# A change to a kernel

A Trainium2 kernel in raw Bass. Each change is traced through the code before it is run; then its result is given, and at the end why.

## The kernel

This version passes the check below. Parts that the changes do not touch are left out, as marked.

~~~python
from contextlib import ExitStack
import numpy as np
import concourse.bass as bass
from concourse import mybir
ALU = mybir.AluOpType
ACT = mybir.ActivationFunctionType
AX = mybir.AxisListType
F32 = mybir.dt.float32
F32R = mybir.dt.float32r
BF16 = mybir.dt.bfloat16
P = 128
LAYERS = 3
HEADS = 4
EPS = 1e-8
LEAK = 0.2
COL_BQ, COL_BK, COL_GAMMA, COL_BETA, COL_BFF, COL_BT = 0, 1, 2, 3, 4, 5
HEAD_OF_SLOT = [0, 2, 1, 3]
ISSUE_ORDER = [0, 2, 1, 3]
def build_program(nc, x_t, ctx_t, ctx_n, w_align, w_qkvf, columns, bv_row, identity, out_t):
    batches, D, S = x_t.shape
    T_CTX = ctx_n.shape[1]
    DT = D // P
    ST = S // P
    DH = D // HEADS
    ROUNDS = batches // 2
    CTX_PAD = T_CTX + T_CTX % 2
    VH = DH + 1
    assert D == 2 * P and S == 2 * P and DH == 64 and batches % 2 == 0 and T_CTX < P
    CHAINS = range(2)
    with ExitStack() as ctx:
        def sb(name, shape, dt=F32):
            return ctx.enter_context(nc.sbuf_tensor(name, shape, dt))
        def sb2(name, shape, dt=F32):
            return [sb(f"{name}_{c}", shape, dt) for c in "ab"]
        def sem(name):
            return ctx.enter_context(nc.semaphore(name))
        def sem2(name):
            return [sem(f"{name}_{c}") for c in "ab"]
# ... lines 39 to 41 left out
        w_hi = sb("w_hi", [P, LAYERS, 4, DT, D], F32R)
        w_lo = sb("w_lo", [P, LAYERS, 4, DT, D], F32R)
        wk0 = sb("wk0", [P, DT, D])
        cols = sb("cols", [P, 6, LAYERS, DT])
        bq_scaled = sb("bq_scaled", [P, LAYERS, DT])
        ident = sb("ident", [P, P])
        ident_bf = sb("ident_bf", [P, P], BF16)
        ones_f = sb("ones_f", [P, P])
        ones_r = sb("ones_r", [P, P], F32R)
        half = sb("half", [P, ST])
        bv = sb("bv", [P, LAYERS, D])
        bv_hi = sb("bv_hi", [P, LAYERS, D], F32R)
        bv_split = sb("bv_split", [P, LAYERS, D], F32R)
        xt = sb2("xt", [P, DT, S])
        xt_hi = sb2("xt_hi", [P, DT, S], F32R)
        xt_lo = sb2("xt_lo", [P, DT, S], F32R)
        ct = sb2("ct", [P, DT, CTX_PAD])
# ... lines 59 to 62 left out
        c_keep = sb2("c_keep", [P, 1])
        align_nmax = sb2("align_nmax", [P, ST])
        align_sum = sb2("align_sum", [P, ST])
        align_rsum = sb2("align_rsum", [P, ST])
        align_e = sb2("align_e", [P, ST, T_CTX])
        align_p = sb2("align_p", [P, ST, T_CTX])
        align_pt = sb2("align_pt", [P, S])
        cw = sb2("cw", [P, D])
        th = sb2("th", [P, DT, S])
        enc_t = sb2("enc_t", [P, DT, S])
        enc_hi = sb2("enc_hi", [P, DT, S], F32R)
        enc_lo = sb2("enc_lo", [P, DT, S], F32R)
        enc_n = sb2("enc_n", [P, ST, D])
        enc_sum = sb2("enc_sum", [P, ST])
        keep_q = sb2("keep_q", [P, ST])
        keep_k = sb2("keep_k", [P, ST])
        keep_bf = sb2("keep_bf", [P, ST], BF16)
        keep_row = sb2("keep_row", [P, S])
        any_keep = sb2("any_keep", [P, 1])
        none_keep = sb2("none_keep", [P, 1])
        keep_v = sb2("keep_v", [P, ST])
        qt = sb2("qt", [P, DT, S])
        kt_raw = sb2("kt_raw", [P, DT, S])
        kt = sb2("kt", [P, DT, S])
        v = sb2("v", [P, ST, HEADS, VH])
        nmax = sb2("nmax", [P, ST, HEADS])
        prob = sb2("prob", [P, ST, HEADS, S])
        prob_t = sb2("prob_t", [P, HEADS, ST, S])
        rsum = sb2("rsum", [P, ST, HEADS])
        rscale = sb2("rscale", [P, ST, HEADS])
        att = sb2("att", [P, ST, D])
        res = sb2("res", [P, ST, D])
        bn = sb2("bn", [P, ST, 6])
        mv = sb2("mv", [P, ST, 2])
        var = sb2("var", [P, ST])
        std = sb2("std", [P, ST])
        std_eps = sb2("std_eps", [P, ST])
        rstd = sb2("rstd", [P, ST])
        z = sb2("z", [P, ST, D])
        ln_t = sb2("ln_t", [P, DT, S])
        ln_hi = sb2("ln_hi", [P, DT, S], F32R)
        ln_lo = sb2("ln_lo", [P, DT, S], F32R)
        ff = sb2("ff", [P, DT, S])
        ffl = sb2("ffl", [P, DT, S])
        ps = [ctx.enter_context(nc.psum_tensor(f"ps_{c}", [P, 4, 512], F32)) for c in "ab"]
        const_in = sem("const_in")
        w_in = [sem(f"w_in_{n}") for n in range(2)]
        wk0_in = sem("wk0_in")
        w_split = sem("w_split")
        const_rd = sem("const_rd")
        bias_rd = sem("bias_rd")
        pad_rd = sem("pad_rd")
# ... lines 115 to 142 stand in the diff
        BANK_AL_X = [0, 3]
# ... lines 144 to 166 stand in the diff
                    alone(tail(A, 0, it_a))
                else:
                    attention(B, 1, it_b, tail(A, 0, it_a))
                attention(A, 1, it_a, *([] if first else [tail(B, 1, it_b)]))
                if first:
                    alone(tail(A, 1, it_a))
                else:
                    attention(B, 2, it_b, tail(A, 1, it_a))
                attention(A, 2, it_a, *([align(B, it_a)] if first else [tail(B, 2, it_b), align(B, it_a)]))
                attention(B, 0, it_a, *([tail(A, 2, it_a)] if last else [tail(A, 2, it_a), align(A, it_a + 1)]))
# ... lines 177 to 186 left out
        W_LOADS = 1 + LAYERS
        @block.sync
        def _(sp):
            def load(c, b):
                sp.dma_start(xt[c][:], x_t[b].rearrange("(k p) s -> p k s", p=P)).then_inc(batch_in[c], 16)
                sp.dma_start(ct[c][:, :, 0:T_CTX], ctx_t[b].rearrange("(k p) s -> p k s", p=P)).then_inc(batch_in[c], 16)
                sp.dma_start(cn[c][0:T_CTX, :], ctx_n[b]).then_inc(batch_in[c], 16)
            sp.dma_start(cols[:], columns).then_inc(const_in, 16)
            sp.dma_start(ident[:], identity).then_inc(const_in, 16)
            sp.dma_start(bv[0:1], bv_row).then_inc(const_in, 16)
            sp.dma_start(bv[32:33], bv_row).then_inc(const_in, 16)
            sp.dma_start(stage_w[:, 0], w_align.rearrange("(k p) n -> p k n", p=P)).then_inc(w_in[0], 16)
            for c in CHAINS:
                load(c, c)
            n = 1
            for l in range(LAYERS):
                for pair in range(2):
                    if n >= 2:
                        sp.wait_ge(w_split, 2 * (n - 1))
                    sp.dma_start(stage_w[:, n % 2].rearrange("p (w k) n -> p w k n", w=2),
                                 w_qkvf[l, 2 * pair:2 * pair + 2].rearrange("w (k p) n -> p w k n", p=P)).then_inc(w_in[n % 2], 16)
                    n += 1
# ... lines 209 to 216 stand in the diff
                sp.dma_start(out_t[it * 2 + c].rearrange("(k p) s -> p k s", p=P), enc_t[c][:]).then_inc(out_sent[c], 16)
            with sp.Fori(0, ROUNDS - 1) as it:
                for c in CHAINS:
                    next_batch(c, it)
                    store(c, it)
            for c in CHAINS:
                store(c, ROUNDS - 1)
            for c in CHAINS:
                sp.wait_ge(out_sent[c], 16 * ROUNDS)
        @block.tensor
        def _(pe):
            def three(out, a_hi, a_lo, b_hi, b_lo, first, last):
# ... lines 229 to 239 stand in the diff
                pe.wait_ge(att_rd[c], nth(it, 0, 0, ST))
                for s in range(ST):
                    for k in range(DT):
                        mm = pe.matmul(ps[c][:, BANK_AL_SCORES, s * P:s * P + T_CTX], xt[c][:, k, s * P:(s + 1) * P],
                                       ct[c][:, k, 0:T_CTX], start=k == 0, stop=k == DT - 1)
                mm.then_inc(al_sc_mm[c], 1)
                pe.wait_ge(ct_split[c], 2 * it + 2)
                for k in range(DT):
                    mm = three(ps[c][0:T_CTX, BANK_AL_CW, 0:D], ct_hi[c][:, k, 0:T_CTX], ct_lo[c][:, k, 0:T_CTX],
                               wa_hi[:, DT + k, :], wa_lo[:, DT + k, :], k == 0, k == DT - 1)
                mm.then_inc(al_cw_mm[c], 1)
            def align_turn(c, it, l):
                pe.wait_ge(al_p_rd[c], it + 1)
                for s in range(ST):
                    mm = pe.transpose(ps[c][0:T_CTX, BANK_AL_SCORES, s * P:(s + 1) * P], align_p[c][:, s, :], ident[:])
                mm.then_inc(al_pt_mm[c], 1)
            def align_out(c, it, l):
                pe.wait_ge(x_split[c], 2 * it + 2)
                pe.wait_ge(lnt_rd[c], nth(it, 0, 0))
                pe.wait_ge(u_rd[c], nth(it, 0, 0))
                for m in range(DT):
                    for k in range(DT):
                        three(ps[c][:, BANK_AL_X[m], 0:S], wa_hi[:, k, m * P:(m + 1) * P], wa_lo[:, k, m * P:(m + 1) * P],
                              xt_hi[c][:, k, :], xt_lo[c][:, k, :], k == 0, False)
                pe.wait_ge(al_pt_rd[c], it + 1)
                pe.wait_ge(cw_rd[c], it + 1)
# ... lines 266 to 272 stand in the diff
                else:
                    pe.wait_ge(att_rd[c], nth(it, l, 0, ST))
                for s in range(ST):
# ... lines 276 to 336 stand in the diff
                    mm.then_inc(pt_mm[c], 1)
            def turn_a(c, it, l):
                turn(c, it, l, (0, 1))
            def turn_b(c, it, l):
# ... lines 341 to 347 stand in the diff
                        h = HEAD_OF_SLOT[j]
                        if s == 0:
                            pe.wait_ge((pta_rd, ptd_rd)[j % 2][c], nth(it, l, j // 2 + 1, 2))
                        for b, (t, n) in enumerate(blocks):
                            mm = pe.matmul(ps[c][:, BANK_MIX + s, h * VH:(h + 1) * VH], prob_t[c][0:n, j, b, s * P:(s + 1) * P],
                                           v[c][0:n, b, h, :], start=b == 0, stop=b == len(blocks) - 1)
                    mm.then_inc(av_mm[c], 1)
            def norm(c, it, l):
                for s in range(ST):
                    pe.wait_ge(z_rd[c], nth(it, l, s + 1, ST))
                    for m in range(DT):
                        mm = pe.transpose(bank2(c, BANK_ZT)[:, m, s * P:(s + 1) * P], z[c][:, s, m * P:(m + 1) * P], ident[:])
                mm.then_inc(zt_mm[c], 1)
# ... lines 361 to 369 stand in the diff
            pe.wait_ge(bias_rd, 3)
            pe.wait_ge(w_split, 2 * (1 + 2 * LAYERS))
            pe.wait_ge(wk0_in, 16)
            run_steps(pe.Fori, lambda name, c, it, l: steps[name](c, it, l) if name in steps else None)
        @block.scalar
        def _(act):
            def col(kind, l, m):
                return cols[:, kind, l, m:m + 1]
            def align_scores(c, it, l):
                act.wait_ge(al_max_rd[c], it + 1)
                for s in range(ST):
                    act.activation(align_e[c][:, s, :], ps[c][:, BANK_AL_SCORES, s * P:s * P + T_CTX], ACT.Exp,
                                   bias=align_nmax[c][:, s:s + 1], accum_out=align_sum[c][:, s:s + 1]).then_inc(al_e_rd[c], 1)
                act.wait_ge(al_cw_mm[c], it + 1)
                act.activation(cw[c][0:T_CTX, :], ps[c][0:T_CTX, BANK_AL_CW, 0:D], ACT.Copy).then_inc(cw_rd[c], 1)
            def align_out(c, it, l):
                for m in range(DT):
                    act.wait_ge(al_x_mm[c], DT * it + m + 1)
# ... lines 388 to 422 stand in the diff
                act.activation(prob_t[c][0:n, j, 0:nb, :], bank2(c, BANK_OF_TURN[j])[0:n, 0:nb, :], ACT.Copy).then_inc(pta_rd[c], 1)
            def turn_a(c, it, l):
                turn(c, it, l, 0)
            def turn_b(c, it, l):
                turn(c, it, l, 2)
            def norm(c, it, l):
                act.wait_ge(zt_mm[c], nth(it, l))
                for m in range(DT):
                    ins = act.activation(ln_t[c][:, m, :], bank2(c, BANK_ZT)[:, m, :], ACT.Identity, bias=col(COL_BETA, l, m),
                                         scale=col(COL_GAMMA, l, m))
                ins.then_inc(lnt_rd[c], 1)
            def enc_high(c, it, l):
                act.wait_ge(enc_rd[c], nth(it, l))
                act.activation(enc_hi[c][:], enc_t[c][:], ACT.Copy).then_inc(enchi_rd[c], 1)
            def encode(c, it, l):
                if l < LAYERS - 1:
                    enc_high(c, it, l + 1)
            def align_split(c, it, l):
                act.wait_ge(batch_in[c], it * 48 + 48)
# ... lines 442 to 453 stand in the diff
        @block.gpsimd
        def _(pool):
            def mix(c, it, l):
                pool.wait_ge(var_rd[c], nth(it, l, 2, ST))
                pool.tensor_tensor(std[c][:], var[c][:], half[:], ALU.pow).then_inc(std_rd[c], 1)
# ... lines 459 to 470 stand in the diff
            def encode(c, it, l):
                last = l == LAYERS - 1
                pool.wait_ge(ffl_rd[c], nth(it, l))
                pool.tensor_tensor(enc_t[c][:], ffl[c][:], ln_t[c][:], ALU.add).then_inc(final_rd[c] if last else enc_rd[c], 1)
                if not last:
                    enc_low(c, it, l + 1)
            def align_out(c, it, l):
                pool.wait_ge(th_rd[c], it + 1)
                pool.wait_ge(out_sent[c], 16 * it)
# ... lines 480 to 486 stand in the diff
            dve.memset(ones_f[:], 1.0).then_inc(bias_rd, 1)
            dve.memset(half[:], 0.5).then_inc(const_rd, 1)
            for c in CHAINS:
                dve.memset(ct_hi[c][:].bitcast(F32), 0.0).then_inc(pad_rd, 1)
                dve.memset(ct_lo[c][:].bitcast(F32), 0.0).then_inc(pad_rd, 1)
            dve.memset(bv_split[:].bitcast(F32), 0.0).then_inc(pad_rd, 1)
            dve.wait_ge(const_in, 64)
            dve.tensor_copy(ident_bf[:], ident[:]).then_inc(const_rd, 1)
            dve.tensor_scalar(bq_scaled[:], cols[:, COL_BQ], float(DH) ** -0.5, None, ALU.mult).then_inc(const_rd, 1)
            dve.wait_ge(bias_rd, 1)
            dve.tensor_copy(ones_r[:], ones_f[:]).then_inc(const_rd, 1)
            dve.tensor_copy(bv_hi[32:33], bv[32:33]).then_inc(pad_rd, 1)
            dve.wait_ge(pad_rd, 6)
            dve.tensor_copy(bv_split[0:1], bv[0:1]).then_inc(bias_rd, 1)
            dve.tensor_tensor(bv_split[32:33], bv[32:33], bv_hi[32:33].bitcast(F32), ALU.subtract).then_inc(bias_rd, 1)
            dests = [(wa_hi[:], wa_lo[:])]
            for l in range(LAYERS):
                for pair in range(2):
                    dests.append(tuple(w[:, l, 2 * pair:2 * pair + 2].rearrange("p w k n -> p (w k) n") for w in (w_hi, w_lo)))
            for n, (hi, lo) in enumerate(dests):
                dve.wait_ge(w_in[n % 2], 16 * (n // 2 + 1))
                dve.tensor_copy(hi, stage_w[:, n % 2]).then_inc(w_split, 1)
                dve.wait_ge(w_split, 2 * n + 1)
                dve.tensor_tensor(lo, stage_w[:, n % 2], hi.bitcast(F32), ALU.subtract).then_inc(w_split, 1)
# ... lines 511 to 517 stand in the diff
                dve.tensor_tensor(ct_lo[c][:, :, 0:T_CTX], ct[c][:, :, 0:T_CTX], ct_hi[c][:, :, 0:T_CTX].bitcast(F32),
                                  ALU.subtract).then_inc(ct_split[c], 1)
                dve.wait_ge(csum_rd[c], it + 1)
                dve.tensor_scalar(c_keep[c][0:T_CTX], c_sum[c][0:T_CTX], 0.0, None, ALU.not_equal).then_inc(ckeep_rd[c], 1)
            def align_scores(c, it, l):
                dve.wait_ge(al_sc_mm[c], it + 1)
                dve.tensor_reduce(align_nmax[c][:], ps[c][:, BANK_AL_SCORES, 0:S].rearrange("p (s t) -> p s t", s=ST)[:, :, 0:T_CTX], AX.X,
                                  ALU.max, negate=True).then_inc(al_max_rd[c], 1)
                dve.wait_ge(al_e_rd[c], 2 * it + 2)
                dve.reciprocal(align_rsum[c][:], align_sum[c][:]).then_inc(al_rs_rd[c], 1)
                dve.wait_ge(al_rs_rd[c], it + 1)
                dve.tensor_tensor(align_p[c][:], align_e[c][:], align_rsum[c][:].unsqueeze(2).broadcast_to([P, ST, T_CTX]),
                                  ALU.mult).then_inc(al_p_rd[c], 1)
# ... lines 531 to 570 stand in the diff
                dve.tensor_copy(prob_t[c][0:n, j, 0:nb, :], bank2(c, BANK_OF_TURN[j])[0:n, 0:nb, :]).then_inc(ptd_rd[c], 1)
            def turn_a(c, it, l):
                turn(c, it, l, 1)
            def turn_b(c, it, l):
                turn(c, it, l, 3)
            def mix(c, it, l):
                att_h = att[c][:].rearrange("p s (h d) -> p s h d", h=HEADS)
                def scale_mix(s):
                    o = ps[c][:, BANK_MIX + s, 0:HEADS * VH].rearrange("p (h d) -> p h d", h=HEADS)
                    dve.wait_ge(av_mm[c], nth(it, l, s + 1, ST))
                    dve.reciprocal(rsum[c][:, s], o[:, :, DH]).then_inc(rsum_rd[c], 1)
                    dve.wait_ge(rsum_rd[c], nth(it, l, s + 1, ST))
                    dve.tensor_scalar(rscale[c][:, s], rsum[c][:, s], keep_q[c][:, s:s + 1], None, ALU.mult).then_inc(rscale_rd[c], 1)
                    dve.wait_ge(rscale_rd[c], nth(it, l, s + 1, ST))
                    dve.tensor_tensor(att_h[:, s], o[:, :, 0:DH], rscale[c][:, s].unsqueeze(2).broadcast_to([P, HEADS, DH]),
                                      ALU.mult).then_inc(att_rd[c], 1)
                def add_input(s):
                    dve.wait_ge(att_rd[c], nth(it, l, s + 1, ST))
                    dve.tensor_tensor(res[c][:, s, :], att[c][:, s, :], enc_n[c][:, s, :], ALU.add).then_inc(res_rd[c], 1)
# ... lines 590 to 592 left out
                def variance(s):
                    dve.wait_ge(mv_rd[c], nth(it, l, s + 1, ST))
                    dve.tensor_scalar(var[c][:, s:s + 1], mv[c][:, s, 1:2], D / (D - 1.0), None, ALU.mult).then_inc(var_rd[c], 1)
# ... lines 596 to 607 left out
            def center(c, it, l):
                dve.wait_ge(std_rd[c], nth(it, l))
                dve.tensor_scalar(std_eps[c][:], std[c][:], EPS, None, ALU.add).then_inc(stde_rd[c], 1)
                dve.wait_ge(stde_rd[c], nth(it, l))
                dve.reciprocal(rstd[c][:], std_eps[c][:]).then_inc(rstd_rd[c], 1)
                dve.wait_ge(rstd_rd[c], nth(it, l))
                for s in range(ST):
                    dve.tensor_scalar(z[c][:, s, :], res[c][:, s, :], mv[c][:, s, 0:1], rstd[c][:, s:s + 1], ALU.subtract,
                                      ALU.mult).then_inc(z_rd[c], 1)
            def norm(c, it, l):
                dve.wait_ge(lnt_rd[c], nth(it, l))
                dve.tensor_copy(ln_hi[c][:], ln_t[c][:]).then_inc(lnhi_rd[c], 1)
                dve.wait_ge(lnhi_rd[c], nth(it, l))
                dve.tensor_tensor(ln_lo[c][:], ln_t[c][:], ln_hi[c][:].bitcast(F32), ALU.subtract).then_inc(lnlo_rd[c], 1)
            def leak(c, it, l):
# ... lines 623 to 629 stand in the diff
    n, layers, d = vectors.shape
    return np.ascontiguousarray(vectors.reshape(n, layers, d // P, P).transpose(3, 0, 1, 2))
def kernel(**inputs):
    import concourse.bacc as bacc
    from concourse.bass_utils import run_bass_kernel_spmd
    a = {k: np.asarray(x) for k, x in inputs.items()}
    bt = a["L0_xattn_trans_b"]
    arrays = {
        "x_t": np.ascontiguousarray(a["x"].transpose(0, 2, 1)),
# ... lines 639 to 642 left out
        "columns": columns_of(np.stack([a["L1_xattn_bq"], a["L1_xattn_bk"], a["L1_xattn_gamma"], a["L1_xattn_beta"],
                                        a["L1_xattn_bff"], np.stack([bt] * LAYERS)])),
# ... lines 645 to 650 left out
    out = nc.dram_tensor("out_t", (b, d, s), F32, kind="ExternalOutput").ap()
    build_program(nc, *aps, out)
    r = run_bass_kernel_spmd(nc, [{f"in_{n}": x for n, x in arrays.items()}], core_ids=[0])
    return np.ascontiguousarray(r.results[0]["out_t"].transpose(0, 2, 1))
~~~

## The check

Each version is built for the chip and then run in the instruction-level simulator with its race detector on. The run must end, and the outputs must be finite and agree with the reference within bounds. A version can fail by a data race, a semaphore race, a deadlock, NaN or inf, wrong values, a read of memory that it has not written, or a refusal by the build. The simulator fills memory that was never written with NaN and refuses most reads of bytes that still belong to an earlier tile.

## Change 1, to the kernel above

~~~diff
--- before.py
+++ after.py
@@ -115,28 +115,34 @@
         batch_in = sem2("batch_in")
         out_sent = sem2("out_sent")
         al_sc_mm, al_cw_mm, al_pt_mm, al_x_mm = (sem2(s) for s in ("al_sc_mm", "al_cw_mm", "al_pt_mm", "al_x_mm"))
-        nat_mm, q_mm, k_mm, row_mm, v_mm = (sem2(s) for s in ("nat_mm", "q_mm", "k_mm", "row_mm", "v_mm"))
+        nat_mm, q_mm, k_mm, row_mm = (sem2(s) for s in ("nat_mm", "q_mm", "k_mm", "row_mm"))
+        va_mm, vb_mm = (sem2(s) for s in ("va_mm", "vb_mm"))
         sc_mm, pt_mm, av_mm, zt_mm, ff_mm = (sem2(s) for s in ("sc_mm", "pt_mm", "av_mm", "zt_mm", "ff_mm"))
         al_e_rd, cw_rd, th_rd = (sem2(s) for s in ("al_e_rd", "cw_rd", "th_rd"))
-        nat_rd, q_rd, kraw_rd, v_rd, p_rd = (sem2(s) for s in ("nat_rd", "q_rd", "kraw_rd", "v_rd", "p_rd"))
+        nat_rd, q_rd, kraw_rd, p_rd = (sem2(s) for s in ("nat_rd", "q_rd", "kraw_rd", "p_rd"))
         pta_rd, lnt_rd, u_rd = (sem2(s) for s in ("pta_rd", "lnt_rd", "u_rd"))
         x_split, ct_split, csum_rd, ckeep_rd = (sem2(s) for s in ("x_split", "ct_split", "csum_rd", "ckeep_rd"))
         al_max_rd, al_rs_rd, al_p_rd, al_pt_rd = (sem2(s) for s in ("al_max_rd", "al_rs_rd", "al_p_rd", "al_pt_rd"))
         keepq_rd, keepk_rd, row_rd, none_rd = (sem2(s) for s in ("keepq_rd", "keepk_rd", "row_rd", "none_rd"))
         keepv_rd, vcol_rd, max_rd, ptd_rd = (sem2(s) for s in ("keepv_rd", "vcol_rd", "max_rd", "ptd_rd"))
         rsum_rd, rscale_rd, att_rd, res_rd, bn_rd = (sem2(s) for s in ("rsum_rd", "rscale_rd", "att_rd", "res_rd", "bn_rd"))
+        va_rd, vb_rd = (sem2(s) for s in ("va_rd", "vb_rd"))
         mv_rd, var_rd, stde_rd, rstd_rd, z_rd = (sem2(s) for s in ("mv_rd", "var_rd", "stde_rd", "rstd_rd", "z_rd"))
         lnhi_rd, ffl_rd, enc_rd, enchi_rd, final_rd = (sem2(s) for s in ("lnhi_rd", "ffl_rd", "enc_rd", "enchi_rd", "final_rd"))
         k_rd, lnlo_rd, enclo_rd = (sem2(s) for s in ("k_rd", "lnlo_rd", "enclo_rd"))
         std_rd = sem2("std_rd")
         def nth(it, l, j=1, per=1):
             return it * (LAYERS * per) + (l * per + j)
+        def nth_vb(it, l):
+            return it * (LAYERS - 1) + l
         def key_blocks(l):
             return [(0, T_CTX)] if l == 0 else [(s * P, P) for s in range(ST)]
         def bank2(c, b):
             return ps[c][:, b].rearrange("p (m s) -> p m s", m=2)
-        BANK_Q, BANK_K, BANK_NATURAL, BANK_ROW = 0, 1, 2, 3
-        BANK_V, BANK_ZT, BANK_FF = 0, 0, 3
+        BANK_Q, BANK_NATURAL, BANK_ROW = 0, 2, 3
+        BANK_K = [[1, 1]] + [[1, 2]] * (LAYERS - 1)
+        BANK_VA, BANK_VB, BANK_ZT = 3, 0, 0
+        BANK_FF = [3, 2]
         BANK_OF_TURN = [1, 2, 0, 3]
         BANK_MIX = 1
         BANK_AL_SCORES, BANK_AL_CW = 1, 2
@@ -144,23 +150,21 @@
         def run_steps(fori, do):
             A, B = 0, 1
             def tail(c, l, it):
-                return [[("center", c, it, l)], [("norm", c, it, l)], [("feed", c, it, l)], [("leak", c, it, l)], [],
-                        [("encode", c, it, l)]]
+                return {1: ["center"], 4: ["norm"], 6: ["feed", "leak"], 8: ["encode"]}, c, l, it
             def align(c, it):
-                return [[("align_split", c, it, 0)], [("align_scores", c, it, 0)], [("align_turn", c, it, 0)], [], [],
-                        [("align_out", c, it, 0)]]
+                return {1: ["align_split"], 4: ["align_scores"], 6: ["align_turn"], 7: ["align_out"]}, c, 0, it
             def attention(c, l, it, *between):
-                for n, names in enumerate((["keys"], ["queries"], ["scores"], ["values"], ["turn_a"], ["turn_b"], ["mix"])):
-                    for name in names:
-                        do(name, c, it, l)
-                    for other in between:
-                        for step in other[n] if n < len(other) else []:
-                            do(*step)
+                head = ["natural", "queries", "keys", "values_a"] if l else ["keys", "values_a", "natural", "queries"]
+                for n, name in enumerate(head + ["scores_a", "scores_b", "values_b", "turn_a", "turn_b", "mix"]):
+                    do(name, c, it, l)
+                    for places, c2, l2, it2 in between:
+                        for other in places.get(n, []):
+                            do(other, c2, it2, l2)
             def alone(*groups):
-                for group in groups:
-                    for part in group:
-                        for step in part:
-                            do(*step)
+                for places, c, l, it in groups:
+                    for n in sorted(places):
+                        for name in places[n]:
+                            do(name, c, it, l)
             def chain_round(it_b, it_a, first, last):
                 attention(A, 0, it_a, *([] if first else [tail(B, 0, it_b)]))
                 if first:
@@ -209,8 +213,8 @@
             sp.dma_start(wk0[:], w_qkvf[0, 1].rearrange("(k p) n -> p k n", p=P)).then_inc(wk0_in, 16)
             def next_batch(c, it):
                 sp.wait_ge(enc_rd[c], nth(it, 0))
-                sp.wait_ge(k_mm[c], nth(it, 0))
-                sp.wait_ge(v_mm[c], nth(it, 0))
+                sp.wait_ge(k_mm[c], nth(it, 0, DT, DT))
+                sp.wait_ge(va_mm[c], nth(it, 0))
                 load(c, (it + 1) * 2 + c)
             def store(c, it):
                 sp.wait_ge(final_rd[c], it + 1)
@@ -229,11 +233,10 @@
                 pe.matmul(out, a_hi, b_hi, start=first, stop=False)
                 pe.matmul(out, a_hi, b_lo, start=False, stop=False)
                 return pe.matmul(out, a_lo, b_hi, start=False, stop=last)
-            def project(out, l, w, hi, lo, blocks=range(DT)):
-                for m in blocks:
-                    for k in range(DT):
-                        mm = three(out[:, m, :], w_hi[:, l, w, k, m * P:(m + 1) * P], w_lo[:, l, w, k, m * P:(m + 1) * P],
-                                   hi[:, k, :], lo[:, k, :], k == 0, k == DT - 1)
+            def project(out, l, w, m, hi, lo):
+                for k in range(DT):
+                    mm = three(out[:, m, :], w_hi[:, l, w, k, m * P:(m + 1) * P], w_lo[:, l, w, k, m * P:(m + 1) * P],
+                               hi[:, k, :], lo[:, k, :], k == 0, k == DT - 1)
                 return mm
             def align_scores(c, it, l):
                 pe.wait_ge(batch_in[c], it * 48 + 48)
@@ -266,7 +269,7 @@
                 for m in range(DT):
                     pe.matmul(ps[c][:, BANK_AL_X[m], 0:S], cw[c][0:T_CTX, m * P:(m + 1) * P], align_pt[c][0:T_CTX, :],
                               start=False, stop=True).then_inc(al_x_mm[c], 1)
-            def keys(c, it, l):
+            def natural(c, it, l):
                 pe.wait_ge(enc_rd[c], nth(it, l))
                 if l == 0:
                     pe.wait_ge(cw_rd[c], it + 1)
@@ -276,61 +279,77 @@
                     for m in range(DT):
                         mm = pe.transpose(bank2(c, BANK_NATURAL)[:, s, m * P:(m + 1) * P], enc_t[c][:, m, s * P:(s + 1) * P], ident[:])
                 mm.then_inc(nat_mm[c], 1)
+            def queries(c, it, l):
+                pe.wait_ge(enchi_rd[c], nth(it, l))
+                pe.wait_ge(enclo_rd[c], nth(it, l))
+                if l > 0:
+                    pe.wait_ge(lnt_rd[c], nth(it, l, 0))
+                for m in range(DT):
+                    mm = project(bank2(c, BANK_Q), l, 0, m, enc_hi[c], enc_lo[c])
+                mm.then_inc(q_mm[c], 1)
+            def keys(c, it, l):
+                def row():
+                    if l == 0:
+                        pe.wait_ge(th_rd[c], it + 1)
+                    else:
+                        pe.wait_ge(u_rd[c], nth(it, l, 0))
+                    pe.wait_ge(keepk_rd[c], 2 * nth(it, l))
+                    for b, (t, n) in enumerate(key_blocks(l)):
+                        mm = pe.matmul(ps[c][:, BANK_ROW, t:t + n], keep_bf[c][0:n, b:b + 1].broadcast_to([n, P]), ident_bf[0:n, 0:n],
+                                       start=True, stop=True)
+                    mm.then_inc(row_mm[c], 1)
                 if l == 0:
                     pe.wait_ge(al_pt_rd[c], it + 1)
                     for m in range(DT):
                         for k in range(DT):
-                            mm = pe.matmul(bank2(c, BANK_K)[:, m, 0:T_CTX], wk0[:, k, m * P:(m + 1) * P], ct[c][:, k, 0:T_CTX],
+                            mm = pe.matmul(bank2(c, BANK_K[l][m])[:, m, 0:T_CTX], wk0[:, k, m * P:(m + 1) * P], ct[c][:, k, 0:T_CTX],
                                            start=k == 0, stop=k == DT - 1)
+                        mm.then_inc(k_mm[c], 1)
+                    row()
                 else:
-                    pe.wait_ge(enchi_rd[c], nth(it, l))
-                    pe.wait_ge(enclo_rd[c], nth(it, l))
-                    mm = project(bank2(c, BANK_K), l, 1, enc_hi[c], enc_lo[c])
-                mm.then_inc(k_mm[c], 1)
-            def queries(c, it, l):
-                pe.wait_ge(enchi_rd[c], nth(it, l))
-                pe.wait_ge(enclo_rd[c], nth(it, l))
-                if l == 0:
-                    pe.wait_ge(th_rd[c], it + 1)
-                else:
-                    pe.wait_ge(lnt_rd[c], nth(it, l, 0))
-                    pe.wait_ge(u_rd[c], nth(it, l, 0))
-                project(bank2(c, BANK_Q), l, 0, enc_hi[c], enc_lo[c], (0,))
-                pe.wait_ge(keepk_rd[c], 2 * nth(it, l))
-                for b, (t, n) in enumerate(key_blocks(l)):
-                    mm = pe.matmul(ps[c][:, BANK_ROW, t:t + n], keep_bf[c][0:n, b:b + 1].broadcast_to([n, P]), ident_bf[0:n, 0:n],
-                                   start=True, stop=True)
-                mm.then_inc(row_mm[c], 1)
-                project(bank2(c, BANK_Q), l, 0, enc_hi[c], enc_lo[c], (1,)).then_inc(q_mm[c], 1)
-            def values(c, it, l):
-                pe.wait_ge(p_rd[c], nth(it, l, 2, 2 * HEADS))
+                    project(bank2(c, BANK_K[l][0]), l, 1, 0, enc_hi[c], enc_lo[c]).then_inc(k_mm[c], 1)
+                    row()
+                    pe.wait_ge(nat_rd[c], nth(it, l))
+                    project(bank2(c, BANK_K[l][1]), l, 1, 1, enc_hi[c], enc_lo[c]).then_inc(k_mm[c], 1)
+            def value_block(c, l, b, bank, half_of_bank):
+                t, n = key_blocks(l)[b]
                 a_hi, a_lo = (ct_hi, ct_lo) if l == 0 else (enc_hi, enc_lo)
-                for b, (t, n) in enumerate(key_blocks(l)):
-                    out = bank2(c, BANK_V)[0:n, b, :]
-                    for k in range(DT):
-                        three(out, a_hi[c][:, k, t:t + n], a_lo[c][:, k, t:t + n], w_hi[:, l, 2, k, :], w_lo[:, l, 2, k, :],
-                              k == 0, False)
-                    mm = pe.matmul(out, ones_r[:, 0:n], bv_split[:, l, :], start=False, stop=True)
-                mm.then_inc(v_mm[c], 1)
-            def scores(c, it, l):
+                out = bank2(c, bank)[0:n, half_of_bank, :]
+                for k in range(DT):
+                    three(out, a_hi[c][:, k, t:t + n], a_lo[c][:, k, t:t + n], w_hi[:, l, 2, k, :], w_lo[:, l, 2, k, :],
+                          k == 0, False)
+                return pe.matmul(out, ones_r[:, 0:n], bv_split[:, l, :], start=False, stop=True)
+            def values_a(c, it, l):
+                pe.wait_ge(row_rd[c], nth(it, l))
+                value_block(c, l, 0, BANK_VA, 0).then_inc(va_mm[c], 1)
+            def values_b(c, it, l):
+                if l > 0:
+                    pe.wait_ge(p_rd[c], nth(it, l, 2, 2 * HEADS))
+                    value_block(c, l, 1, BANK_VB, 0).then_inc(vb_mm[c], 1)
+            def scores(c, it, l, s):
                 n = T_CTX if l == 0 else S
-                pe.wait_ge(q_rd[c], nth(it, l))
-                pe.wait_ge(k_rd[c], nth(it, l))
-                for s in range(ST):
-                    if s == 1:
-                        pe.wait_ge(nat_rd[c], nth(it, l))
-                        pe.wait_ge(row_rd[c], nth(it, l))
-                    for j in ISSUE_ORDER:
-                        h = HEAD_OF_SLOT[j]
-                        rows = slice(DH * (h % 2), DH * (h % 2) + DH)
-                        mm = pe.matmul(bank2(c, 2 * s + j // 2)[:, j % 2, 0:n], qt[c][rows, h // 2, s * P:(s + 1) * P],
-                                       kt[c][rows, h // 2, 0:n], start=True, stop=True)
-                    mm.then_inc(sc_mm[c], 1)
+                for j in ISSUE_ORDER:
+                    h = HEAD_OF_SLOT[j]
+                    if s == 0 and h % 2 == 0:
+                        pe.wait_ge(q_rd[c], nth(it, l, h // 2 + 1, DT))
+                        pe.wait_ge(k_rd[c], nth(it, l, h // 2 + 1, DT))
+                    rows = slice(DH * (h % 2), DH * (h % 2) + DH)
+                    mm = pe.matmul(bank2(c, 2 * s + j // 2)[:, j % 2, 0:n], qt[c][rows, h // 2, s * P:(s + 1) * P],
+                                   kt[c][rows, h // 2, 0:n], start=True, stop=True)
+                mm.then_inc(sc_mm[c], 1)
+            def scores_a(c, it, l):
+                pe.wait_ge(q_rd[c], nth(it, l, DT, DT))
+                pe.wait_ge(kraw_rd[c], nth(it, l, DT, DT))
+                scores(c, it, l, 0)
+            def scores_b(c, it, l):
+                pe.wait_ge(nat_rd[c], nth(it, l))
+                pe.wait_ge(va_rd[c], nth(it, l))
+                scores(c, it, l, 1)
             def turn(c, it, l, slots):
                 for j in slots:
                     pe.wait_ge(p_rd[c], nth(it, l, HEADS + j + 1, 2 * HEADS))
-                    if BANK_OF_TURN[j] == BANK_V:
-                        pe.wait_ge(v_rd[c], nth(it, l))
+                    if BANK_OF_TURN[j] == BANK_VB and l > 0:
+                        pe.wait_ge(vb_rd[c], nth_vb(it, l))
                     for b, (t, n) in enumerate(key_blocks(l)):
                         for s in range(ST):
                             mm = pe.transpose(bank2(c, BANK_OF_TURN[j])[0:n, b, s * P:(s + 1) * P], prob[c][:, s, j, t:t + n], ident[:])
@@ -341,7 +360,9 @@
                 turn(c, it, l, (2, 3))
             def mix(c, it, l):
                 pe.wait_ge(vcol_rd[c], nth(it, l))
-                pe.wait_ge(v_rd[c], nth(it, l))
+                pe.wait_ge(va_rd[c], nth(it, l))
+                if l > 0:
+                    pe.wait_ge(vb_rd[c], nth_vb(it, l))
                 blocks = key_blocks(l)
                 for s in range(ST):
                     for j in range(HEADS):
@@ -361,9 +382,11 @@
             def feed(c, it, l):
                 pe.wait_ge(lnhi_rd[c], nth(it, l))
                 pe.wait_ge(lnlo_rd[c], nth(it, l))
-                project(bank2(c, BANK_FF), l, 3, ln_hi[c], ln_lo[c]).then_inc(ff_mm[c], 1)
+                for m in range(DT):
+                    project(bank2(c, BANK_FF[m]), l, 3, m, ln_hi[c], ln_lo[c]).then_inc(ff_mm[c], 1)
             steps = dict(align_scores=align_scores, align_turn=align_turn, align_out=align_out,
-                         keys=keys, queries=queries, scores=scores, values=values, turn_a=turn_a, turn_b=turn_b, mix=mix,
+                         natural=natural, queries=queries, keys=keys, values_a=values_a, values_b=values_b, scores_a=scores_a,
+                         scores_b=scores_b, turn_a=turn_a, turn_b=turn_b, mix=mix,
                          norm=norm, feed=feed)
             pe.wait_ge(const_in, 64)
             pe.wait_ge(const_rd, 4)
@@ -388,35 +411,39 @@
                     ins = act.activation(th[c][:, m, :], ps[c][:, BANK_AL_X[m], 0:S], ACT.Tanh, bias=col(COL_BT, 0, m))
                 ins.then_inc(th_rd[c], 1)
                 enc_high(c, it, 0)
-            def keys(c, it, l):
+            def natural(c, it, l):
                 act.wait_ge(nat_mm[c], nth(it, l))
                 for s in range(ST):
                     ins = act.activation(enc_n[c][:, s, :], bank2(c, BANK_NATURAL)[:, s, :], ACT.Copy, accum_out=enc_sum[c][:, s:s + 1])
                 ins.then_inc(nat_rd[c], 1)
+            def queries(c, it, l):
+                for m in range(DT):
+                    act.wait_ge(q_mm[c], nth(it, l))
+                    act.activation(qt[c][:, m, :], bank2(c, BANK_Q)[:, m, :], ACT.Relu, bias=bq_scaled[:, l, m:m + 1],
+                                   scale=float(DH) ** -0.5).then_inc(q_rd[c], 1)
+            def keys(c, it, l):
                 n = T_CTX if l == 0 else S
-                act.wait_ge(k_mm[c], nth(it, l))
-                act.wait_ge(k_rd[c], nth(it, l, 0))
-                for m in range(DT):
-                    ins = act.activation(kt_raw[c][:, m, 0:n], bank2(c, BANK_K)[:, m, 0:n], ACT.Relu, bias=col(COL_BK, l, m))
-                ins.then_inc(kraw_rd[c], 1)
-            def queries(c, it, l):
+                def raw(m):
+                    act.wait_ge(k_mm[c], nth(it, l, m + 1 if l else DT, DT))
+                    if m == 0:
+                        act.wait_ge(k_rd[c], nth(it, l, 0, DT))
+                    act.activation(kt_raw[c][:, m, 0:n], bank2(c, BANK_K[l][m])[:, m, 0:n], ACT.Relu, bias=col(COL_BK, l, m)
+                                   ).then_inc(kraw_rd[c], 1)
+                raw(0)
+                act.wait_ge(row_mm[c], nth(it, l))
+                act.activation(keep_row[c][:, 0:n], ps[c][:, BANK_ROW, 0:n], ACT.Copy, accum_out=any_keep[c][:]).then_inc(row_rd[c], 1)
+                raw(1)
+            def exps(c, it, l, s):
                 n = T_CTX if l == 0 else S
-                act.wait_ge(row_mm[c], nth(it, l))
-                act.wait_ge(k_rd[c], nth(it, l, 0))
-                act.activation(keep_row[c][:, 0:n], ps[c][:, BANK_ROW, 0:n], ACT.Copy, accum_out=any_keep[c][:]).then_inc(row_rd[c], 1)
-                act.wait_ge(q_mm[c], nth(it, l))
-                for m in range(DT):
-                    ins = act.activation(qt[c][:, m, :], bank2(c, BANK_Q)[:, m, :], ACT.Relu, bias=bq_scaled[:, l, m:m + 1],
-                                         scale=float(DH) ** -0.5)
-                ins.then_inc(q_rd[c], 1)
-            def scores(c, it, l):
-                n = T_CTX if l == 0 else S
-                for s in range(ST):
-                    for j in range(HEADS):
-                        if j % 2 == 0:
-                            act.wait_ge(max_rd[c], nth(it, l, 2 * s + j // 2 + 1, 2 * ST))
-                        act.activation(prob[c][:, s, j, 0:n], bank2(c, 2 * s + j // 2)[:, j % 2, 0:n], ACT.Exp,
-                                       bias=nmax[c][:, s, j:j + 1]).then_inc(p_rd[c], 1)
+                for j in range(HEADS):
+                    if j % 2 == 0:
+                        act.wait_ge(max_rd[c], nth(it, l, 2 * s + j // 2 + 1, 2 * ST))
+                    act.activation(prob[c][:, s, j, 0:n], bank2(c, 2 * s + j // 2)[:, j % 2, 0:n], ACT.Exp,
+                                   bias=nmax[c][:, s, j:j + 1]).then_inc(p_rd[c], 1)
+            def scores_b(c, it, l):
+                exps(c, it, l, 0)
+            def values_b(c, it, l):
+                exps(c, it, l, 1)
             def turn(c, it, l, j):
                 n, nb = (T_CTX, 1) if l == 0 else (P, ST)
                 act.wait_ge(pt_mm[c], nth(it, l, j + 1, HEADS))
@@ -442,12 +469,12 @@
                 act.wait_ge(al_x_mm[c], DT * it)
                 act.activation(xt_hi[c][:], xt[c][:], ACT.Copy).then_inc(x_split[c], 1)
             def leak(c, it, l):
-                act.wait_ge(ff_mm[c], nth(it, l))
-                for m in range(DT):
-                    ins = act.activation(ff[c][:, m, :], bank2(c, BANK_FF)[:, m, :], ACT.Identity, bias=col(COL_BFF, l, m))
+                for m in range(DT):
+                    act.wait_ge(ff_mm[c], nth(it, l, m + 1, DT))
+                    ins = act.activation(ff[c][:, m, :], bank2(c, BANK_FF[m])[:, m, :], ACT.Identity, bias=col(COL_BFF, l, m))
                 ins.then_inc(u_rd[c], 1)
-            steps = dict(align_split=align_split, align_scores=align_scores, align_out=align_out, keys=keys, queries=queries,
-                         scores=scores, turn_a=turn_a, turn_b=turn_b, norm=norm, leak=leak, encode=encode)
+            steps = dict(align_split=align_split, align_scores=align_scores, align_out=align_out, natural=natural, keys=keys, queries=queries,
+                         scores_b=scores_b, values_b=values_b, turn_a=turn_a, turn_b=turn_b, norm=norm, leak=leak, encode=encode)
             act.wait_ge(const_in, 64)
             act.wait_ge(const_rd, 4)
             run_steps(act.Fori, lambda name, c, it, l: steps[name](c, it, l) if name in steps else None)
@@ -459,12 +486,6 @@
             def align_split(c, it, l):
                 pool.wait_ge(x_split[c], 2 * it + 1)
                 pool.tensor_tensor(xt_lo[c][:], xt[c][:], xt_hi[c][:].bitcast(F32), ALU.subtract).then_inc(x_split[c], 1)
-            def queries(c, it, l):
-                n = T_CTX if l == 0 else S
-                pool.wait_ge(kraw_rd[c], nth(it, l))
-                pool.wait_ge(row_rd[c], nth(it, l))
-                pool.tensor_tensor(kt[c][:, :, 0:n], kt_raw[c][:, :, 0:n],
-                                   keep_row[c][:, 0:n].unsqueeze(1).broadcast_to([P, DT, n]), ALU.mult).then_inc(k_rd[c], 1)
             def enc_low(c, it, l):
                 pool.wait_ge(enchi_rd[c], nth(it, l))
                 pool.tensor_tensor(enc_lo[c][:], enc_t[c][:], enc_hi[c][:].bitcast(F32), ALU.subtract).then_inc(enclo_rd[c], 1)
@@ -480,7 +501,7 @@
                 pool.tensor_tensor(enc_t[c][:], th[c][:], xt[c][:], ALU.add).then_inc(enc_rd[c], 1)
                 enc_low(c, it, 0)
             pool.wait_ge(const_rd, 4)
-            steps = dict(mix=mix, queries=queries, encode=encode, align_split=align_split, align_out=align_out)
+            steps = dict(mix=mix, encode=encode, align_split=align_split, align_out=align_out)
             run_steps(pool.Fori, lambda name, c, it, l: steps[name](c, it, l) if name in steps else None)
         @block.vector
         def _(dve):
@@ -511,7 +532,7 @@
             def align_split(c, it, l):
                 dve.wait_ge(batch_in[c], it * 48 + 48)
                 dve.wait_ge(pad_rd, 6)
-                dve.wait_ge(v_mm[c], nth(it, 0, 0))
+                dve.wait_ge(va_mm[c], nth(it, 0, 0))
                 dve.tensor_copy(ct_hi[c][:, :, 0:T_CTX], ct[c][:, :, 0:T_CTX]).then_inc(ct_split[c], 1)
                 dve.tensor_reduce(c_sum[c][0:T_CTX], cn[c][0:T_CTX, :], AX.X, ALU.add).then_inc(csum_rd[c], 1)
                 dve.wait_ge(ct_split[c], 2 * it + 1)
@@ -531,40 +552,52 @@
             def align_turn(c, it, l):
                 dve.wait_ge(al_pt_mm[c], it + 1)
                 dve.tensor_copy(align_pt[c][0:T_CTX, :], ps[c][0:T_CTX, BANK_AL_SCORES, 0:S]).then_inc(al_pt_rd[c], 1)
-            def keys(c, it, l):
+            def flag_keys(c, l, src):
+                n, nb = (T_CTX, 1) if l == 0 else (P, ST)
+                dve.tensor_copy(keep_bf[c][0:n, 0:nb], src).then_inc(keepk_rd[c], 1)
+                dve.tensor_copy(keep_k[c][0:n, 0:nb], src).then_inc(keepk_rd[c], 1)
+            def natural(c, it, l):
                 dve.wait_ge(nat_rd[c], nth(it, l))
                 dve.tensor_scalar(keep_q[c][:], enc_sum[c][:], 0.0, None, ALU.not_equal).then_inc(keepq_rd[c], 1)
-                n, nb = (T_CTX, 1) if l == 0 else (P, ST)
+                if l > 0:
+                    dve.wait_ge(keepq_rd[c], nth(it, l))
+                    flag_keys(c, l, keep_q[c][:])
+            def keys(c, it, l):
+                n, nb, keys = (T_CTX, 1, T_CTX) if l == 0 else (P, ST, S)
                 if l == 0:
-                    src = c_keep[c][0:n, 0:1]
-                else:
-                    dve.wait_ge(keepq_rd[c], nth(it, l))
-                    src = keep_q[c][:]
-                dve.tensor_copy(keep_k[c][0:n, 0:nb], src).then_inc(keepk_rd[c], 1)
-                dve.tensor_copy(keep_bf[c][0:n, 0:nb], src).then_inc(keepk_rd[c], 1)
-            def queries(c, it, l):
-                n, nb, keys = (T_CTX, 1, T_CTX) if l == 0 else (P, ST, S)
+                    flag_keys(c, l, c_keep[c][0:n, 0:1])
                 dve.wait_ge(row_rd[c], nth(it, l))
                 dve.tensor_scalar(none_keep[c][:], any_keep[c][:], 0.0, None, ALU.is_equal).then_inc(none_rd[c], 1)
+                for m in range(DT):
+                    dve.wait_ge(kraw_rd[c], nth(it, l, m + 1, DT))
+                    dve.tensor_tensor(kt[c][:, m, 0:keys], kt_raw[c][:, m, 0:keys], keep_row[c][:, 0:keys], ALU.mult).then_inc(k_rd[c], 1)
                 dve.wait_ge(none_rd[c], nth(it, l))
                 dve.tensor_scalar(keep_v[c][0:n, 0:nb], keep_k[c][0:n, 0:nb], none_keep[c][0:n, 0:1], None,
                                   ALU.max).then_inc(keepv_rd[c], 1)
                 dve.wait_ge(keepv_rd[c], nth(it, l))
                 dve.tensor_copy(v[c][0:n, 0:nb, :, DH], keep_v[c][0:n, 0:nb].unsqueeze(2).broadcast_to([n, nb, HEADS])
                                 ).then_inc(vcol_rd[c], 1)
-            def scores(c, it, l):
+            def maxes(c, it, l, s):
                 n = T_CTX if l == 0 else S
-                for s in range(ST):
-                    dve.wait_ge(sc_mm[c], nth(it, l, s + 1, ST))
-                    for b in range(2):
-                        dve.tensor_reduce(nmax[c][:, s, 2 * b:2 * b + 2], bank2(c, 2 * s + b)[:, :, 0:n],
-                                          AX.X, ALU.max, negate=True).then_inc(max_rd[c], 1)
-            def values(c, it, l):
-                dve.wait_ge(v_mm[c], nth(it, l))
-                for b, (t, k) in enumerate(key_blocks(l)):
-                    ins = dve.tensor_scalar(v[c][0:k, b, :, 0:DH], bank2(c, BANK_V)[0:k, b, :].rearrange("p (h d) -> p h d", h=HEADS),
-                                            keep_v[c][0:k, b:b + 1], 0.0, ALU.mult, ALU.max)
-                ins.then_inc(v_rd[c], 1)
+                dve.wait_ge(sc_mm[c], nth(it, l, s + 1, ST))
+                for b in range(2):
+                    dve.tensor_reduce(nmax[c][:, s, 2 * b:2 * b + 2], bank2(c, 2 * s + b)[:, :, 0:n],
+                                      AX.X, ALU.max, negate=True).then_inc(max_rd[c], 1)
+            def scores_a(c, it, l):
+                maxes(c, it, l, 0)
+            def scores_b(c, it, l):
+                maxes(c, it, l, 1)
+            def value_block(c, l, b, bank, half_of_bank):
+                t, n = key_blocks(l)[b]
+                return dve.tensor_scalar(v[c][0:n, b, :, 0:DH], bank2(c, bank)[0:n, half_of_bank, :].rearrange("p (h d) -> p h d", h=HEADS),
+                                         keep_v[c][0:n, b:b + 1], 0.0, ALU.mult, ALU.max)
+            def values_a(c, it, l):
+                dve.wait_ge(va_mm[c], nth(it, l))
+                value_block(c, l, 0, BANK_VA, 0).then_inc(va_rd[c], 1)
+            def values_b(c, it, l):
+                if l > 0:
+                    dve.wait_ge(vb_mm[c], nth_vb(it, l))
+                    value_block(c, l, 1, BANK_VB, 0).then_inc(vb_rd[c], 1)
             def turn(c, it, l, j):
                 n, nb = (T_CTX, 1) if l == 0 else (P, ST)
                 dve.wait_ge(pt_mm[c], nth(it, l, j + 1, HEADS))
@@ -623,7 +656,8 @@
                 dve.wait_ge(u_rd[c], nth(it, l))
                 dve.scalar_tensor_tensor(ffl[c][:], ff[c][:], LEAK, ff[c][:], ALU.mult, ALU.max).then_inc(ffl_rd[c], 1)
             steps = dict(align_split=align_split, align_scores=align_scores, align_turn=align_turn,
-                         keys=keys, queries=queries, scores=scores, values=values, turn_a=turn_a, turn_b=turn_b, mix=mix,
+                         natural=natural, keys=keys, values_a=values_a, values_b=values_b, scores_a=scores_a,
+                         scores_b=scores_b, turn_a=turn_a, turn_b=turn_b, mix=mix,
                          center=center, norm=norm, leak=leak)
             run_steps(dve.Fori, lambda name, c, it, l: steps[name](c, it, l) if name in steps else None)
 def columns_of(vectors):
~~~

### Trace

1. Hunks in order.
 - Semaphores: `v_mm`/`v_rd` split into `va_*`/`vb_*`; `nth_vb` added; `BANK_K` becomes per layer and half; `BANK_VA, BANK_VB, BANK_ZT = 3, 0, 0`; `BANK_FF = [3, 2]`.
 - `run_steps`: tail places {1 center, 4 norm, 6 feed+leak, 8 encode}, align places {1 split, 4 scores, 6 turn, 7 out}; attention has ten steps, with another order at l=0.
 - SP: `next_batch` waits `k_mm` at 2 per layer, and `va_mm`.
 - PE: `project` handles one m; new natural, queries, keys with row, values_a/b, scores_a/b; turn and mix waits; feed in two banks.
 - ACT: natural, queries, keys, `exps`, two-part leak.
 - Pool: `queries` removed, so `kt` moves to DVE.
 - DVE: `flag_keys`, keys, maxes and value blocks.

2. Are the K counts right? PE increments `k_mm` twice per layer, at l=0 too. ACT `raw(0)` at l=0 waits `nth(it,0,2,2)` = 6it+2, so both halves of bank 1 are written before it reads. At l=1, it=0, raw(0) waits 3 and raw(1) waits 4. Meanwhile PE writes row in bank 3, then K m=1 in bank 2 after `nat_rd`. ACT reads bank 1 during this, so no bank is shared.

3. Is the removed Pool block replaced? Its waits were `kraw_rd` and `row_rd`. DVE keys waits `row_rd` at nth(it,l) and `kraw_rd` at m+1, then writes `kt[:, m]`, incrementing `k_rd` twice per layer. ACT reuse of `kt_raw` waits `k_rd` at `nth(it, l, 0, DT)`: 2 for l=1. `keep_row` is written after that same wait. Both SBUF inputs of the DVE product start at partition 0, legal float32.

4. Are `keep_bf`, `keep_k` and `v` complete? PE row waits `2 * nth(it, l)`, so both copies of `flag_keys` are done. DVE reads `keep_k` after `row_rd`, which follows row_mm. At l=0 `c_keep` was written in align_split, and the later `al_rs_rd` wait follows a later DVE instruction. The Trainium skill says VectorE is a strict FIFO, and that one intervening DVE operation or a semaphore removes the stale read. For values_a at l=0, `keep_v` is read behind the wait for `keepv_rd`.

5. Are the attention banks of one chain free?
 - Bank 3: row waits `th_rd` or `u_rd`; VA waits `row_rd`; scores_b waits `va_rd`.
 - Bank 0: Q waits `lnt_rd` at l>0, and at l=0 follows the `th_rd` wait in row(); scores_a waits `q_rd` 2 of 2; VB waits `p_rd` at 2 of 8, after the exps of slots 0 and 1; turn slot 2 waits `vb_rd`.
 - Bank 2: K m=1 waits `nat_rd`; scores_a already waited `kraw_rd` at DT, so scores_b may write.
 `nth_vb` gives it=0: 1, 2; it=1: 3, 4, matching two increments per round.

6. Does the second FF bank meet the alignment? `BANK_FF[1]` is 2 and `BANK_AL_CW` is 2. In `attention(A, 2, ...)` with tail(B,2) and align(B), PE runs at place 4 norm(B) then align_scores(B), writing cw into bank 2. ACT reads it in `act.activation(cw[c][0:T_CTX, :], ...)` at place 4. PE feed(B) comes at place 6, after values_b(A,2), which waits `p_rd[A]`. Those exps are issued on ACT at place 5, after the cw read, and ACT is strict FIFO. That wait orders the write in this case.

7. The other placement is `attention(B, 0, it_a, tail(A, 2, it_a), align(A, it_a + 1))`. For it_a=0, PE issues:
 - place 4: scores_a(B,0), norm(A,2), align_scores(A,1), whose last matmuls write A's bank 2;
 - place 5: scores_b(B,0), waiting `nat_rd[B]` (ACT place 2) and `va_rd[B]` (DVE place 1);
 - place 6: values_b(B,0), empty because of `if l > 0`; then feed(A,2).
 feed waits only `lnhi_rd[A]` and `lnlo_rd[A]` at 3. DVE produces both in norm(A) at place 4, before its own align_scores(A). PE next writes bank 3, then bank 2 through `project(bank2(c, BANK_FF[m]), ...)` with m=1.

8. Does anything hold that write until ACT has read cw? ACT at place 4 must do norm(A), wait `al_max_rd[A]`, run two exps, wait `al_cw_mm[A]`, then read bank 2 and increment `cw_rd[A]`. PE waits for `cw_rd[A]` only in align_out (place 7) and natural; `al_p_rd` only in align_turn, issued after feed. No other chain reaches PE. After lnlo, PE needs six matmuls before bank 2, while DVE still owes a reduction and ACT two exps before the cw read starts. The write is unordered with the read, and likely lands first or on top of it. The Trainium skill's PSUM page makes TensorE writing and ScalarE reading one bank and quadrant together a collision. Earlier FF used bank 3 only.

9. Does the changed placement also stop the run? Pool align_out(A,1) at place 7 does `pool.wait_ge(out_sent[c], 16 * it)` = 16. The SP store of A for round 0 waits `final_rd[A]` >= 1, incremented only by Pool encode(A,2,0), now at place 8. Pool waits on its own later instruction: a cycle. Formerly both were at index 5 with tail first. So a hang follows one place after the race.

10. Both faults need at least two rounds; the top-level calls and the batch count are left out, but the SP loop over `ROUNDS - 1` points to them. In the first such attention(B,0), feed(A,2) at place 6 meets the unordered bank 2 access, and its absence of order holds on every schedule. PE reaches it before depending on the Pool wait of place 7, which would hang the run with certainty. With the race detector on, the forecast is the race on A's bank 2, with the deadlock close behind as the alternative report.

Verdict before the run: it fails with a data race (chance of passing: 3 in 100).

### Result

The version failed with a data race.

~~~text
PsumBankConflict: PSUM bank conflict (core 0): Activation READ(ps_a) and the earlier PE WRITE(ps_a) both use PSUM bank 2, partitions 0-31, and nothing orders them: the earlier instruction is PE instruction #366 and engine Activation is only synchronized with PE instructions through #350.
Prior Instruction I-653 :  PE Matmult out=[dt.float32@ps_a_set+1280:[[2048, 128], [1, 256]]] in=[dt.float32r@ln_hi_a_set+256:[[512, 128], [1, 256]], dt.float32r@w_lo_set+6016:[[6144, 128], [1, 128]]] start_tensor_calc=False stop_tensor_calc=True tile_size=(128, 128) tile_position=(0, 0)  update:S[ff_mm_a]++1
Current Instruction I-2870 : ACT Activation wait:S[al_cw_mm_a]>=2 out=[dt.float32@cw_a_set:[[256, 77], [1, 256]]] in=[dt.float32@ps_a_set+1024:[[2048, 77], [1, 256]], 0, 1, 0] func=ActivationFunctionType.Copy  update:S[cw_rd_a]++1
~~~

## Trying a fix

Steps 7 and 8 found this race: PE #366 is feed's m=1 write to `ps_a` at 1280, and the Activation read at 1024, waiting `al_cw_mm_a` >= 2, is cw's; both lie in bank 2. Step 9's Pool cycle needs mending too. Scores after feed, behind `u_rd`, and `align_out` after encode suit every round.

~~~diff
--- before.py
+++ after.py
@@ -153,5 +153,5 @@
                 return {1: ["center"], 4: ["norm"], 6: ["feed", "leak"], 8: ["encode"]}, c, l, it
             def align(c, it):
-                return {1: ["align_split"], 4: ["align_scores"], 6: ["align_turn"], 7: ["align_out"]}, c, 0, it
+                return {1: ["align_split"], 6: ["align_scores"], 7: ["align_turn"], 8: ["align_out"]}, c, 0, it
             def attention(c, l, it, *between):
                 head = ["natural", "queries", "keys", "values_a"] if l else ["keys", "values_a", "natural", "queries"]
@@ -248,4 +248,5 @@
                 mm.then_inc(al_sc_mm[c], 1)
                 pe.wait_ge(ct_split[c], 2 * it + 2)
+                pe.wait_ge(u_rd[c], nth(it, 0, 0))
                 for k in range(DT):
                     mm = three(ps[c][0:T_CTX, BANK_AL_CW, 0:D], ct_hi[c][:, k, 0:T_CTX], ct_lo[c][:, k, 0:T_CTX],
~~~

The tail precedes align in each shared place, so feed and leak finish with bank 2 before cw is written: `u_rd` at 3it counts every leak of the earlier rounds. Pool issues encode before it waits on `out_sent`, so the store can run. The new PE wait needs only ACT's leak of the same place, whose feed is already issued. The remaining risk is a fault in left-out lines or another bank reuse that the first race hid. Chance of passing: 85 in 100.

The patched version passed the check.

The pass confirms that cw's write to bank 2 now waits for the leak's reads, through `u_rd`, and that the run ends; the patched version was not run on a chip. This cures the race. It keeps the second feed bank and gives up align's earlier scores, exps and output beside the attention steps. The two edits ran together, and no run showed step 9's hang, so the need for each is unproven by a run.

## Why change 1 failed

A write to a PSUM bank must be ordered, by a wait or a chain of waits, against another engine's read in the same bank and quadrant, disjoint columns included; the Trainium skill's PSUM page guards by bank and quadrant. Before the change both feed halves lay in bank 3, and `align_out` waited for `u_rd` before writing there. On a chip, feed may collide with the read of cw, which raises an error and corrupts data.

The trace in hindsight. The forecast was right. Steps 7 and 8 decided it, and both hold. Step 10 rested on left-out top-level calls for a second round; the wait for `al_cw_mm_a` at 2 confirms that one is built. The hang of step 9 appeared in no run, but the code supports it: Pool's `out_sent` wait at place 7 needs its own `encode` at place 8. The patched version puts `align_out` at place 8, where the tail's `encode` is issued first.

To carry over. When a change moves an output to another PSUM bank and also shifts the interleaving of steps, list every user of that bank in the same chain, and find for each the wait, or the chain of waits, that orders the new write after the last read. Check moved waits for ones that need a later instruction of the same engine.
